# Full kernel, first version: gated cross-attention with int8-grid projections and an fp8-weight gated FFN, hand-synchronised over five engines

A Trainium2 kernel in raw Bass, reviewed for correctness before it was run.

## The reference

~~~python
import numpy as np
import jax
import jax.numpy as jnp
def _softmax(x, axis=-1):
    return jax.nn.softmax(x, axis=axis)
def _gelu(x):
    return jax.nn.gelu(x, approximate=True)
def _silu(x):
    return jax.nn.silu(x)
def _sigmoid(x):
    return jax.nn.sigmoid(x)
def _layernorm(x, axis=-1, eps=1e-05):
    m = jnp.mean(x, axis=axis, keepdims=True)
    v = jnp.var(x, axis=axis, keepdims=True)
    return (x - m) / jnp.sqrt(v + eps)
def _scatter_add(tgt, idx, src, axis=0):
    return tgt.at[idx].add(src)
def _segment_sum(src, seg, n):
    return jax.ops.segment_sum(src, seg, n)
kernel_name = 'mk_flamingo_gated_d1_seqx_r4_ab5aec'
def setup_inputs(seed: int=0):
    np.random.seed(seed)
    _w = jnp.asarray
    def _rec_inputs():
        import jax
        import jax.numpy as jnp
        _rk = jax.random.key(seed)
        x = -0.0003929 + 0.9999 * jax.random.normal(jax.random.fold_in(_rk, 1), (4, 512, 512), jnp.float32)
        _lenS = 512 - jax.random.randint(jax.random.fold_in(_rk, 7), (4,), 0, max(1, 512 // 4) + 1, jnp.int32)
        _lenS2 = 1024 - jax.random.randint(jax.random.fold_in(_rk, 8), (4,), 0, max(1, 1024 // 4) + 1, jnp.int32)
        _ctx_2048P = jax.random.normal(jax.random.fold_in(_rk, 11), (4, 16, 512), jnp.float32)
        _ctx_2048c = jax.random.dirichlet(jax.random.fold_in(_rk, 511), 0.3 * jnp.ones((16,), jnp.float32), (4, 1024))
        _ctx_2048t = jnp.einsum('bsk,bkd->bsd', _ctx_2048c, _ctx_2048P)
        _ctx_2048t = _ctx_2048t * jax.lax.rsqrt(jnp.mean(jnp.square(_ctx_2048t)) + 1e-12) * 0.953939
        ctx_2048 = -0.000514642 + 1.00011 * (_ctx_2048t + 0.3 * jax.random.normal(jax.random.fold_in(_rk, 611), (4, 1024, 512), jnp.float32))
        _g = jax.random.normal(jax.random.fold_in(_rk, 9001), (2, 1), jnp.float32)
        _g = jnp.sign(_g) * jnp.maximum(jnp.abs(_g), 1.0) + (_g == 0) * 1.0
        g_xattn = _g[0]
        g_ffn = _g[1]
        return (x, ctx_2048, g_xattn, g_ffn)
    x, ctx_2048, g_xattn, g_ffn = _rec_inputs()
    def _L0_xattn_setup():
        import jax, jax.numpy as jnp
        import numpy as np
        NUM_HEADS = 16
        def _qdq(x):
            s = jnp.maximum(jnp.max(jnp.abs(x), axis=-1, keepdims=True) / 127.0, 1e-08)
            return jnp.clip(jnp.round(x / s), -127.0, 127.0) * s
        key = jax.random.key(seed)
        ks = jax.random.split(key, 8)
        B, N, M, D = (2, 1024, 128, 512)
        w_std = 0.02
        return {'x': jax.random.normal(ks[0], (B, N, D), jnp.float32), 'cond': jax.random.normal(ks[1], (B, M, D), jnp.float32), 'wq': jax.random.normal(ks[2], (D, D), jnp.float32) * w_std, 'bq': jax.random.normal(ks[3], (D,), jnp.float32) * w_std, 'wkv': jax.random.normal(ks[4], (2 * D, D), jnp.float32) * w_std, 'bkv': jax.random.normal(ks[5], (2 * D,), jnp.float32) * w_std, 'wp': jax.random.normal(ks[6], (D, D), jnp.float32) * w_std, 'bp': jax.random.normal(ks[7], (D,), jnp.float32) * w_std}
    _L0_xattn_all = _L0_xattn_setup()
    _L0_xattn_in = {k: v for k, v in _L0_xattn_all.items() if k in ('wq', 'bq', 'wkv', 'bkv', 'wp', 'bp')}
    del _L0_xattn_all
    def _L0_ffn_setup():
        import jax, jax.numpy as jnp
        import numpy as np
        B, S, H, I = (1, 64, 512, 1536)
        def _quantized_matmul(x, w, scale):
            wq = w.astype(jnp.float8_e4m3fn).astype(x.dtype)
            y = jnp.einsum('bsi,io->bso', x, wq)
            return y * scale
        key = jax.random.key(seed)
        ks = jax.random.split(key, 7)
        return {'x': jax.random.normal(ks[0], (B, S, H), dtype=jnp.float32), 'gate_w': jax.random.normal(ks[1], (H, I), dtype=jnp.float32) * 0.02, 'up_w': jax.random.normal(ks[2], (H, I), dtype=jnp.float32) * 0.02, 'down_w': jax.random.normal(ks[3], (I, H), dtype=jnp.float32) * 0.02, 'gate_scale': jax.random.uniform(ks[4], (I,), dtype=jnp.float32, minval=0.5, maxval=1.5), 'up_scale': jax.random.uniform(ks[5], (I,), dtype=jnp.float32, minval=0.5, maxval=1.5), 'down_scale': jax.random.uniform(ks[6], (H,), dtype=jnp.float32, minval=0.5, maxval=1.5)}
    _L0_ffn_all = _L0_ffn_setup()
    _L0_ffn_in = {k: v for k, v in _L0_ffn_all.items() if k in ('gate_w', 'up_w', 'down_w', 'gate_scale', 'up_scale', 'down_scale')}
    del _L0_ffn_all
    return {'x': x, 'ctx_2048': ctx_2048, 'g_xattn': g_xattn, 'g_ffn': g_ffn, 'L0_xattn_wq': _L0_xattn_in['wq'], 'L0_xattn_bq': _L0_xattn_in['bq'], 'L0_xattn_wkv': _L0_xattn_in['wkv'], 'L0_xattn_bkv': _L0_xattn_in['bkv'], 'L0_xattn_wp': _L0_xattn_in['wp'], 'L0_xattn_bp': _L0_xattn_in['bp'], 'L0_ffn_gate_w': _L0_ffn_in['gate_w'], 'L0_ffn_up_w': _L0_ffn_in['up_w'], 'L0_ffn_down_w': _L0_ffn_in['down_w'], 'L0_ffn_gate_scale': _L0_ffn_in['gate_scale'], 'L0_ffn_up_scale': _L0_ffn_in['up_scale'], 'L0_ffn_down_scale': _L0_ffn_in['down_scale']}
def reference(x, ctx_2048, g_xattn, g_ffn, L0_xattn_wq, L0_xattn_bq, L0_xattn_wkv, L0_xattn_bkv, L0_xattn_wp, L0_xattn_bp, L0_ffn_gate_w, L0_ffn_up_w, L0_ffn_down_w, L0_ffn_gate_scale, L0_ffn_up_scale, L0_ffn_down_scale):
    import jax
    import jax.numpy as jnp
    def _L0_xattn_ref(x, cond, wq, bq, wkv, bkv, wp, bp):
        import jax, jax.numpy as jnp
        import numpy as np
        NUM_HEADS = 16
        def _qdq(x):
            s = jnp.maximum(jnp.max(jnp.abs(x), axis=-1, keepdims=True) / 127.0, 1e-08)
            return jnp.clip(jnp.round(x / s), -127.0, 127.0) * s
        B, N, C = x.shape
        M = cond.shape[1]
        H = NUM_HEADS
        Dh = C // H
        q = _qdq(x) @ _qdq(wq).T + bq
        kv = cond @ wkv.T + bkv
        k, v = jnp.split(kv, 2, axis=-1)
        q = q.reshape(B, N, H, Dh)
        k = k.reshape(B, M, H, Dh)
        v = v.reshape(B, M, H, Dh)
        scale = 1.0 / np.sqrt(Dh)
        attn = jax.nn.softmax(jnp.einsum('bnhd,bmhd->bhnm', q, k) * scale, axis=-1)
        o = jnp.einsum('bhnm,bmhd->bnhd', attn, v).reshape(B, N, C)
        out = _qdq(o) @ _qdq(wp).T + bp
        return out
    def _L0_ffn_ref(x, gate_w, up_w, down_w, gate_scale, up_scale, down_scale):
        import jax, jax.numpy as jnp
        import numpy as np
        B, S, H, I = (1, 64, 512, 1536)
        def _quantized_matmul(x, w, scale):
            wq = w.astype(jnp.float8_e4m3fn).astype(x.dtype)
            y = jnp.einsum('bsi,io->bso', x, wq)
            return y * scale
        gate = jax.nn.silu(_quantized_matmul(x, gate_w, gate_scale))
        up = _quantized_matmul(x, up_w, up_scale)
        fuse = gate * up
        return _quantized_matmul(fuse, down_w, down_scale)
    x = x + jnp.tanh(g_xattn[0]) * _L0_xattn_ref(_layernorm(x, axis=-1), ctx_2048, L0_xattn_wq, L0_xattn_bq, L0_xattn_wkv, L0_xattn_bkv, L0_xattn_wp, L0_xattn_bp)
    x = x + jnp.tanh(g_ffn[0]) * _L0_ffn_ref(_layernorm(x, axis=-1), L0_ffn_gate_w, L0_ffn_up_w, L0_ffn_down_w, L0_ffn_gate_scale, L0_ffn_up_scale, L0_ffn_down_scale)
    return x
_drawn_inputs = setup_inputs
def setup_inputs(seed=0):
    import zlib
    import numpy as np
    out = dict(_drawn_inputs(seed))
    spreads = {}
    factors = {'L0_xattn_wq': 8.0, 'L0_xattn_bq': 173.902, 'L0_xattn_bkv': 7.759, 'L0_xattn_bp': 3.729}
    for name, (base, spread) in spreads.items():
        noise = np.random.default_rng([zlib.crc32(name.encode()), seed]).standard_normal(out[name].shape)
        drawn = base * np.exp(spread * noise) if base else spread * noise
        out[name] = jnp.asarray(drawn.astype(out[name].dtype))
    for name, factor in factors.items():
        out[name] = (out[name] * factor).astype(out[name].dtype)
    return out
~~~

## The kernel

A first version; none has passed the check yet.

The kernel computes the whole gated block for four batches: layernorm, quantised Q and output projections, K/V with fp16 high/low pairs, 16-head softmax attention, and an FFN whose weights are rounded to the e4m3 grid on chip. Scores are made transposed from 96 stacked rows (khi·qhi + khi·qlo + klo·qhi). A 97th row carries the negated row maximum, so exp reads PSUM directly. PSUM is divided into rings per phase, large SBUF regions are shared by phases that do not overlap, and one semaphore per event is counted as batch × uses. Batch 0 is emitted apart from the loop so that weight rounding hides behind attention.

~~~python
from contextlib import ExitStack
import numpy as np
import concourse.bass as bass
from concourse import mybir
ALU = mybir.AluOpType
ACT = mybir.ActivationFunctionType
AX = mybir.AxisListType
F32 = mybir.dt.float32
F16 = mybir.dt.float16
BF16 = mybir.dt.bfloat16
I32 = mybir.dt.int32
P = 128
B, N, C = 4, 512, 512
M = 1024
H, DH = 16, 32
F = 1536
HG = P // DH
G = H // HG
CT, NT, MT, FT = C // P, N // P, M // P, F // P
SCALE = 1.0 / float(np.sqrt(DH))
EPS = 1e-5
ROUND = 1.5 * 2.0 ** 23
CMAX = 60000.0
A_RING = (0, 1, 2, 5, 6, 7)
A_K, A_SX, A_XT, A_Q, A_V = 0, 8, 9, 13, 17
A_USES = 25
S_RING = (0, 1, 2)
M_RING = (3, 4)
M_GROUP = HG * NT * 2 + 1
M_USES = G * M_GROUP
O_BANKS, DEN_BANK = (5, 6), 7
D_DEN, D_O, D_OQT, D_PROJ, D_X2T, D_GU, D_DOWN = 0, 1, 5, 9, 13, 17, 41
D_USES = 45
UNITS = G * MT
MAX_PLAN = (6, 6, 6, 5, 5, 4, 0, 0)
SHIFT_UNIT = 6
P_SLOTS = 8
CTX_CHUNK = 256
CHUNKS = M // CTX_CHUNK
WCH = 512
W_STEPS = 3 * (C * F // P // WCH)
STACK_DMAS = 6 * HG
D_FREES = 21
DVE_SETUP = 58
DVE_STEPS = 52
MAX0_PLAN = (0, 4, 6, 6, 6, 6, 4, 0)
def d_frees(u):
    return u + 1 if u < D_GU else D_GU + u - D_DOWN + 1
def m_pieces(plan, t):
    return range(sum(plan[:t]), sum(plan[:t + 1]))
class Steps:
    def __init__(self, eng, sem, per):
        self.eng, self.sem, self.per, self.n, self.b = eng, sem, per, 0, 0
    def batch(self, b):
        assert self.n in (0, self.per), self.n
        self.b, self.n = b, 0
    def mark(self, ins):
        ins.then_inc(self.sem, 1)
        self.n += 1
        return self.n
    def wait(self, n):
        self.eng.wait_ge(self.sem, self.b * self.per + n)
def build(nc, ctxT, x, wq, wkvT, wp, gate_w, up_w, down_w, bqT, bkT, bv, bp, gsT, usT, ds,
          g_x, g_f, out):
    with ExitStack() as ctx:
        def sb(name, shape, dt=F32):
            return ctx.enter_context(nc.sbuf_tensor(name, shape, dt))
        def sem(name):
            return ctx.enter_context(nc.semaphore(name))
        ps = ctx.enter_context(nc.psum_tensor("ps", [P, 8, 512], F32))
        identf = sb("identf", [P, P])
        identb = sb("identb", [P, P], BF16)
        onesf = sb("onesf", [P, P])
        zero = sb("zero", [P, 1])
        mhalf = sb("mhalf", [P, NT])
        esel = sb("esel", [P, G, DH])
        wkv_hi = sb("wkv_hi", [P, CT, 2 * C], F16)
        wkv_lo = sb("wkv_lo", [P, CT, 2 * C], F16)
        wqT = sb("wqT", [P, CT, C], BF16)
        wpT = sb("wpT", [P, CT, C], BF16)
        w_gate = sb("w_gate", [P, CT, F], F16)
        w_up = sb("w_up", [P, CT, F], F16)
        w_down = sb("w_down", [P, FT, C], F16)
        bv_bc = sb("bv_bc", [P, C])
        swp_bc = sb("swp_bc", [P, C])
        bp_bc = sb("bp_bc", [P, C])
        ds_bc = sb("ds_bc", [P, C])
        bq_c = sb("bq_c", [P, CT])
        bk_c = sb("bk_c", [P, CT])
        gs_c = sb("gs_c", [P, FT])
        us_c = sb("us_c", [P, FT])
        g_c = sb("g_c", [P, 2])
        tg_c = sb("tg_c", [P, 2])
        sw_q = sb("sw_q", [P, CT])
        sw_p = sb("sw_p", [P, CT])
        small = sb("small", [P, 64])
        cf = sb("cf", [P, CT, CTX_CHUNK])
        ctx_hi = sb("ctx_hi", [P, CT, M], F16)
        ctx_lo = sb("ctx_lo", [P, CT, M], F16)
        w_in = sb("w_in", [P, 2, WCH])
        w_mag = sb("w_mag", [P, 2, WCH])
        xres = sb("xres", [P, NT, C])
        xq = sb("xq", [P, NT, C], BF16)
        xqT = sb("xqT", [P, CT, N], BF16)
        vv = sb("vv", [P, MT, C])
        kst = sb("kst", [P, 2, HG, M], F16)
        qst = sb("qst", [P, 2, HG, N], F16)
        crow = sb("crow", [HG, 2, N], F16)
        mx = sb("mx", [P, HG, NT, 2])
        cm = sb("cm", [P, NT, HG])
        st6 = sb("st6", [P, NT, 6])
        mv = sb("mv", [P, NT, 2])
        rstd = sb("rstd", [P, NT])
        am = sb("am", [P, NT])
        sx = sb("sx", [P, NT])
        rs = sb("rs", [P, NT])
        rden = sb("rden", [P, NT, H])
        k_reg = sb("k_reg", [P, 2, CT * M], F16)
        q_reg = sb("q_reg", [P, 2, CT * N], F16)
        khi = k_reg[:, 0, :].rearrange("p (c m) -> p c m", c=CT)
        klo = k_reg[:, 1, :].rearrange("p (c m) -> p c m", c=CT)
        qhi = q_reg[:, 0, :].rearrange("p (c n) -> p c n", c=CT)
        qlo = q_reg[:, 1, :].rearrange("p (c n) -> p c n", c=CT)
        onrm = k_reg[:, 0, :].bitcast(F32).rearrange("p (t n) -> p t n", t=NT)
        x2 = onrm
        x2T = k_reg[:, 1, :].rearrange("p (s c n) -> p s c n", s=2, c=CT)
        tmp = q_reg[:, 0, :].bitcast(F32).rearrange("p (s n) -> p s n", s=2)
        fus = q_reg[:, 1, :].bitcast(F32).rearrange("p (s n) -> p s n", s=2)
        denT = tmp[:, 0, :]
        r1 = sb("r1", [P, 12, 512])
        prob = r1[:, 0:P_SLOTS, :]
        oT = r1[:, 8:12, :]
        xn = r1[:, 0:4, :]
        sx_bc = r1[:, 4, :]
        diag = r1[:, 5, :]
        qt = r1[:, 6:8, :]
        f2 = r1[:, :, :].rearrange("p a n -> p (a n)").bitcast(F16).rearrange(
            "p (s t n) -> p s t n", s=2, t=FT)
        wst = r1[:, 0:4, :]
        wkst = vv[:, :, :].rearrange("p (c a) n -> p c (a n)", c=CT)
        consts_in, wq_in, wp_in, wkv_in = sem("consts_in"), sem("wq_in"), sem("wp_in"), sem("wkv_in")
        pool_setup, dve_setup, act_setup, pe_setup = (sem("pool_setup"), sem("dve_setup"),
                                                      sem("act_setup"), sem("pe_setup"))
        w_loaded = [sem("w_loaded0"), sem("w_loaded1")]
        rows_set = sem("rows_set")
        w_magnitude, w_done, w_step = sem("w_magnitude"), sem("w_done"), sem("w_step")
        ctx_in, ctx_hi_done, ctx_ready = sem("ctx_in"), sem("ctx_hi_done"), sem("ctx_ready")
        x_in, x_read, x_biased, stored, x_done = (sem("x_in"), sem("x_read"), sem("x_biased"),
                                                  sem("stored"), sem("x_done"))
        a_full, a_free, a_hi = sem("a_full"), sem("a_free"), sem("a_hi")
        dve_step, var_ready, rstd_ready = sem("dve_step"), sem("var_ready"), sem("rstd_ready")
        qt_ready = sem("qt_ready")
        xq_ready, diag_ready = sem("xq_ready"), sem("diag_ready")
        stack_in = [sem("stack_in0"), sem("stack_in1")]
        m_full, m_free, cm_ready, crow_ready, shift_in = (
            sem("m_full"), sem("m_free"), sem("cm_ready"), sem("crow_ready"), sem("shift_in"))
        s_full, exp_done, p_used = sem("s_full"), sem("exp_done"), sem("p_used")
        o_full, o_out, den_out = sem("o_full"), sem("o_out"), sem("den_out")
        d_full, d_free, x2_hi, silu_done, fu_ready, f_hi, f_ready = (
            sem("d_full"), sem("d_free"), sem("x2_hi"), sem("silu_done"), sem("fu_ready"),
            sem("f_hi"), sem("f_ready"))
        def bank(n, rows=P, dt=F32):
            v = ps[0:rows, n, :]
            return v if dt == F32 else v.bitcast(dt)
        def a_bank(u):
            return A_RING[u % len(A_RING)]
        w_steps = []
        for src, dst in ((gate_w, w_gate), (up_w, w_up)):
            s = src.rearrange("(c p) f -> p c f", p=P)
            for c in range(CT):
                for k in range(F // WCH):
                    w_steps.append((s[:, c, k * WCH:(k + 1) * WCH], dst[:, c, k * WCH:(k + 1) * WCH]))
        s = down_w.rearrange("(c p) f -> p c f", p=P)
        for c in range(FT):
            w_steps.append((s[:, c, :], w_down[:, c, :]))
        assert len(w_steps) == W_STEPS
        def hi_count(b, n):
            return b * (8 + CT) + CT + n + 1
        block = ctx.enter_context(nc.Block())
        def batches(eng, body):
            body(0, True)
            with eng.Fori(1, B) as b:
                body(b, False)
        @block.sync
        def _(sp):
            sp.dma_start(wkst[:, 0:2, :], wkvT.rearrange("(c p) o -> p c o", p=P)[:, 0:2, :]).then_inc(wkv_in, 16)
            sp.dma_start(wkst[:, 2:4, :], wkvT.rearrange("(c p) o -> p c o", p=P)[:, 2:4, :]).then_inc(wkv_in, 16)
            for dst, src in ((bq_c[:, :], bqT), (bk_c[:, :], bkT), (gs_c[:, :], gsT), (us_c[:, :], usT),
                             (bv_bc[:, :], bv.partition_broadcast(P)), (bp_bc[:, :], bp.partition_broadcast(P)),
                             (ds_bc[:, :], ds.partition_broadcast(P)),
                             (g_c[:, 0:1], g_x.partition_broadcast(P)), (g_c[:, 1:2], g_f.partition_broadcast(P))):
                sp.dma_start(dst, src).then_inc(consts_in, 16)
            sp.dma_start(wst, wq.rearrange("(t p) c -> p t c", p=P)).then_inc(wq_in, 16)
            sp.wait_ge(dve_setup, 4 * 6)
            sp.dma_start(wst, wp.rearrange("(t p) c -> p t c", p=P)).then_inc(wp_in, 16)
            def body(b, first):
                if not first:
                    sp.wait_ge(stored, b * 16)
                sp.dma_start(xres[:, :, :], x[b].rearrange("(t p) c -> p t c", p=P)).then_inc(x_in, 16)
                for g in range(G):
                    sp.wait_ge(a_free, b * A_USES + A_Q + g + 1)
                    if not (first and g < 2):
                        sp.wait_ge(s_full, (b * G + g - 1) * MT * HG)
                    for j in range(HG):
                        rows = slice(j * DH, (j + 1) * DH)
                        for q4, (ksrc, qsrc) in enumerate(((khi, qhi), (khi, qlo), (klo, qhi))):
                            dst = slice(q4 * DH, (q4 + 1) * DH)
                            sp.dma_start(kst[dst, g % 2, j, :], ksrc[rows, g, :]).then_inc(stack_in[g % 2], 16)
                            sp.dma_start(qst[dst, g % 2, j, :], qsrc[rows, g, :]).then_inc(stack_in[g % 2], 16)
                sp.wait_ge(x_done, b * NT + NT)
                sp.dma_start(out[b].rearrange("(t p) c -> p t c", p=P), xres[:, :, :]).then_inc(stored, 16)
            batches(sp, body)
            sp.wait_ge(stored, B * 16)
        @block.gpsimd
        def _(pool):
            nc.gpsimd.memset(identf[:, :], 0.0).then_inc(pool_setup, 1)
            nc.gpsimd.memset(esel[:, :, :], 0.0).then_inc(pool_setup, 1)
            nc.gpsimd.memset(zero[:, :], 0.0).then_inc(pool_setup, 1)
            pool.dma_start(cf[:, :, :], ctxT[0].rearrange("(c p) m -> p c m", p=P)[:, :, 0:CTX_CHUNK]).then_inc(ctx_in, 16)
            pool.wait_ge(pool_setup, 1)
            nc.gpsimd.affine_select(out=identf[:, :], in_=identf[:, :], compare_op=ALU.not_equal, fill=1.0,
                                    base=0, pattern=[[-1, P]], channel_multiplier=1).then_inc(pool_setup, 1)
            nc.gpsimd.memset(onesf[:, :], 1.0).then_inc(pool_setup, 1)
            nc.gpsimd.memset(mhalf[:, :], -0.5).then_inc(pool_setup, 1)
            pool.wait_ge(pool_setup, 4)
            nc.gpsimd.tensor_copy(identb[:, :], identf[:, :]).then_inc(pool_setup, 1)
            def load_ctx(b, c):
                pool.dma_start(cf[:, :, :], ctxT[b].rearrange("(c p) m -> p c m", p=P)[
                    :, :, c * CTX_CHUNK:(c + 1) * CTX_CHUNK]).then_inc(ctx_in, 16)
            def split_ctx(b, c):
                n = b * CHUNKS + c + 1
                pool.wait_ge(ctx_in, n * 16)
                cols = slice(c * CTX_CHUNK, (c + 1) * CTX_CHUNK)
                nc.gpsimd.tensor_tensor(ctx_hi[:, :, cols], cf[:, :, :], zero[:, 0:1].unsqueeze(2).broadcast_to([P, CT, CTX_CHUNK]),
                                        ALU.add).then_inc(ctx_hi_done, 1)
                pool.wait_ge(ctx_hi_done, n)
                nc.gpsimd.tensor_tensor(ctx_lo[:, :, cols], cf[:, :, :], ctx_hi[:, :, cols],
                                        ALU.subtract).then_inc(ctx_ready, 1)
                pool.wait_ge(ctx_ready, n)
            def w_load(k):
                pool.dma_start(w_in[:, k % 2, :], w_steps[k][0]).then_inc(w_loaded[k % 2], 16)
            def body(b, first):
                for c in range(CHUNKS):
                    if c == 0 and not first:
                        pool.wait_ge(a_full, b * A_USES)
                    if not (first and c == 0):
                        load_ctx(b, c)
                    split_ctx(b, c)
                if first:
                    w_load(0)
                    w_load(1)
                    nc.gpsimd.memset(kst[96:97, :, :, :], 1.0).then_inc(rows_set, 1)
                    pool.wait_ge(rows_set, 1)
                    for g in range(G):
                        nc.gpsimd.memset(esel[:, g, g:g + 1], 1.0).then_inc(rows_set, 1)
                pool.wait_ge(var_ready, b * 2 + 1)
                nc.gpsimd.tensor_tensor(rstd[:, :], mv[:, :, 1], mhalf[:, :], ALU.pow).then_inc(rstd_ready, 1)
                for t in range(NT):
                    pool.wait_ge(x_read, b * NT + t + 1)
                    if first and t == 0:
                        pool.wait_ge(act_setup, 2)
                    nc.gpsimd.tensor_tensor(xres[:, t, :], xres[:, t, :], bp_bc[:, :], ALU.add).then_inc(x_biased, 1)
                if first:
                    for k in range(W_STEPS):
                        pool.wait_ge(w_magnitude, k + 1)
                        nc.gpsimd.tensor_tensor(w_in[:, k % 2, :], w_in[:, k % 2, :], w_mag[:, k % 2, :],
                                                ALU.add).then_inc(w_step, 1)
                        pool.wait_ge(w_step, k + 1)
                        nc.gpsimd.tensor_tensor(w_steps[k][1], w_in[:, k % 2, :], w_mag[:, k % 2, :],
                                                ALU.subtract).then_inc(w_done, 1)
                        if k + 2 < W_STEPS:
                            pool.wait_ge(w_done, k + 1)
                            w_load(k + 2)
                pool.wait_ge(var_ready, b * 2 + 2)
                nc.gpsimd.tensor_tensor(rstd[:, :], mv[:, :, 1], mhalf[:, :], ALU.pow).then_inc(rstd_ready, 1)
                for i in range(FT):
                    pool.wait_ge(f_hi, b * FT + i + 1)
                    nc.gpsimd.tensor_tensor(f2[:, 1, i, :], fus[:, i % 2, :], f2[:, 0, i, :],
                                            ALU.subtract).then_inc(f_ready, 1)
            batches(pool, body)
        @block.scalar
        def _(act):
            act.wait_ge(wkv_in, 32)
            for c in range(CT):
                nc.scalar.copy(wkv_hi[:, c, :], wkst[:, c, :]).then_inc(a_hi, 1)
            act.wait_ge(consts_in, 9 * 16)
            nc.scalar.activation(tg_c[:, :], g_c[:, :], ACT.Tanh).then_inc(act_setup, 1)
            act.wait_ge(act_setup, 1)
            nc.scalar.activation(bp_bc[:, :], bp_bc[:, :], ACT.Copy, scale=tg_c[:, 0:1]).then_inc(act_setup, 1)
            nc.scalar.activation(ds_bc[:, :], ds_bc[:, :], ACT.Copy, scale=tg_c[:, 1:2]).then_inc(act_setup, 1)
            act.wait_ge(pe_setup, 3)
            nc.scalar.activation(swp_bc[:, :], bank(2), ACT.Copy, scale=tg_c[:, 0:1]).then_inc(act_setup, 1)
            def send_shifts(b, g):
                act.wait_ge(crow_ready, b * G + g + 1)
                act.dma_start(qst[96:97, g % 2, :, :], crow[0:HG, g % 2, :]).then_inc(shift_in, 16)
            def body(b, first):
                for u in range(A_K, A_K + 8):
                    ct, half = u // 2, u % 2
                    act.wait_ge(a_full, b * A_USES + u + 1)
                    nc.scalar.activation(khi[:, ct, half * 512:(half + 1) * 512], bank(a_bank(u)), ACT.Identity,
                                         bias=bk_c[:, ct:ct + 1]).then_inc(a_hi, 1)
                for ct in range(CT):
                    act.wait_ge(qt_ready, b * CT + ct + 1)
                    nc.scalar.activation(qhi[:, ct, :], qt[:, ct % 2, :], ACT.Identity,
                                         bias=bq_c[:, ct:ct + 1]).then_inc(a_hi, 1)
                send_shifts(b, 0)
                for u in range(UNITS):
                    g, t = divmod(u, MT)
                    if u >= 2:
                        act.wait_ge(p_used, b * UNITS + u - 1)
                    for j in range(HG):
                        i = u * HG + j
                        act.wait_ge(s_full, b * UNITS * HG + i + 1)
                        nc.scalar.activation(prob[:, i % P_SLOTS, :], bank(S_RING[i % 3]), ACT.Exp,
                                             scale=SCALE).then_inc(exp_done, 1)
                    if t == 1 and g > 0:
                        act.wait_ge(o_full, b * G + g)
                        nc.scalar.copy(oT[:, g - 1, :], bank(O_BANKS[(g - 1) % 2])).then_inc(o_out, 1)
                    if t == SHIFT_UNIT and g + 1 < G:
                        send_shifts(b, g + 1)
                act.wait_ge(p_used, (b + 1) * UNITS)
                nc.scalar.copy(denT, bank(DEN_BANK)).then_inc(den_out, 1)
                nc.scalar.copy(oT[:, G - 1, :], bank(O_BANKS[(G - 1) % 2])).then_inc(o_out, 1)
                for c in range(CT):
                    u = D_X2T + c
                    act.wait_ge(d_full, b * D_USES + u + 1)
                    nc.scalar.copy(x2T[:, 0, c, :], bank(u % 8)).then_inc(x2_hi, 1)
                def f_split(i):
                    act.wait_ge(fu_ready, b * FT + i + 1)
                    nc.scalar.copy(f2[:, 0, i, :], fus[:, i % 2, :]).then_inc(f_hi, 1)
                for i in range(FT):
                    u = D_GU + 2 * i
                    act.wait_ge(d_full, b * D_USES + u + 1)
                    if i >= 2:
                        act.wait_ge(fu_ready, b * FT + i - 1)
                    nc.scalar.activation(tmp[:, i % 2, :], bank(u % 8), ACT.Silu,
                                         scale=gs_c[:, i:i + 1]).then_inc(silu_done, 1)
                    if i >= 1:
                        f_split(i - 1)
                f_split(FT - 1)
            batches(act, body)
        @block.vector
        def _(dve):
            step = Steps(dve, dve_step, DVE_STEPS)
            setup = [0]
            def chain(ins):
                ins.then_inc(dve_setup, 1)
                setup[0] += 1
                dve.wait_ge(dve_setup, setup[0])
            def quantise_weight(dst_scale, t, rows):
                w = wst[:, t, :]
                chain(nc.vector.tensor_reduce(small[:, 0:1], w, AX.X, ALU.max, apply_absolute_value=True))
                chain(nc.vector.tensor_scalar(dst_scale[:, t:t + 1], small[:, 0:1], 1.0 / 127.0, 1e-8, ALU.mult, ALU.max))
                chain(nc.vector.reciprocal(small[:, 1:2], dst_scale[:, t:t + 1]))
                chain(nc.vector.tensor_scalar(w, w, small[:, 1:2], 127.0, ALU.mult, ALU.min))
                chain(nc.vector.tensor_scalar(w, w, -127.0, ROUND, ALU.max, ALU.add))
                chain(nc.vector.tensor_scalar(rows[:, t, :], w, -ROUND, None, ALU.add))
            dve.wait_ge(wq_in, 16)
            for t in range(CT):
                quantise_weight(sw_q, t, xq)
            dve.wait_ge(a_hi, CT)
            for c in range(CT):
                chain(nc.vector.tensor_tensor(wkv_lo[:, c, :], wkst[:, c, :], wkv_hi[:, c, :], ALU.subtract))
            dve.wait_ge(pe_setup, 1)
            chain(nc.vector.tensor_copy(wqT[:, :, :].rearrange("p (a c) n -> p a c n", a=2),
                                        ps[:, 0:2, :].bitcast(BF16).rearrange("p a (c n) -> p a c n", c=2)))
            dve.wait_ge(wp_in, 16)
            for t in range(CT):
                quantise_weight(sw_p, t, xq)
            dve.wait_ge(pool_setup, 5)
            for t in range(CT):
                chain(nc.vector.tensor_scalar(diag[:, t * P:(t + 1) * P], identf[:, :], sw_p[:, t:t + 1], None, ALU.mult))
            dve.wait_ge(pe_setup, 2)
            chain(nc.vector.tensor_copy(wpT[:, :, :].rearrange("p (a c) n -> p a c n", a=2),
                                        ps[:, 0:2, :].bitcast(BF16).rearrange("p a (c n) -> p a c n", c=2)))
            assert setup[0] == DVE_SETUP, setup[0]
            dve.wait_ge(act_setup, 4)
            w_next = [0]
            def w_magnitudes():
                k = w_next[0]
                if k == W_STEPS:
                    return
                w_next[0] += 1
                dve.wait_ge(w_loaded[k % 2], 16 * (k // 2 + 1))
                if k >= 2:
                    dve.wait_ge(w_done, k - 1)
                nc.vector.tensor_scalar(w_mag[:, k % 2, :].bitcast(I32), w_in[:, k % 2, :].bitcast(I32),
                                        0x7F800000, None, ALU.bitwise_and).then_inc(dve_setup, 1)
                dve.wait_ge(dve_setup, DVE_SETUP + k + 1)
                nc.vector.tensor_scalar(w_mag[:, k % 2, :], w_mag[:, k % 2, :], 2.0 ** -6, 1.5 * 2.0 ** 20,
                                        ALU.max, ALU.mult).then_inc(w_magnitude, 1)
            def scales(src):
                for t in range(NT):
                    n = step.mark(nc.vector.tensor_reduce(am[:, t:t + 1], src[:, t, :], AX.X, ALU.max,
                                                          apply_absolute_value=True))
                step.wait(n)
                n = step.mark(nc.vector.tensor_scalar(sx[:, :], am[:, :], 1.0 / 127.0, 1e-8, ALU.mult, ALU.max))
                step.wait(n)
                return step.mark(nc.vector.reciprocal(rs[:, :], sx[:, :]))
            def to_integers(src):
                n1 = [step.mark(nc.vector.tensor_scalar(src[:, t, :], src[:, t, :], rs[:, t:t + 1], 127.0,
                                                        ALU.mult, ALU.min)) for t in range(NT)]
                n2 = []
                for t in range(NT):
                    step.wait(n1[t])
                    n2.append(step.mark(nc.vector.tensor_scalar(src[:, t, :], src[:, t, :], -127.0, ROUND,
                                                                ALU.max, ALU.add)))
                for t in range(NT):
                    step.wait(n2[t])
                    nc.vector.tensor_scalar(xq[:, t, :], src[:, t, :], -ROUND, None, ALU.add).then_inc(xq_ready, 1)
            def layernorm(b, k, dst, after):
                for t in range(NT):
                    after(t)
                    n = step.mark(nc.vector.bn_stats(st6[:, t, :], xres[:, t, :]))
                step.wait(n)
                nc.vector.memset(small[:, 8:9], 0.0)
                for t in range(NT):
                    m = step.mark(nc.vector.bn_aggr(mv[:, t, :], st6[:, t, :]))
                step.wait(m)
                nc.vector.tensor_scalar(mv[:, :, 1], mv[:, :, 1], EPS, None, ALU.add).then_inc(var_ready, 1)
                dve.wait_ge(rstd_ready, b * 2 + k + 1)
                return [nc.vector.tensor_scalar(dst[:, t, :], xres[:, t, :], mv[:, t, 0:1], rstd[:, t:t + 1],
                                                ALU.subtract, ALU.mult) for t in range(NT)]
            def piece_max(b, g, i):
                u = g * M_GROUP + i
                j, t, half = i // (NT * 2), i // 2 % NT, i % 2
                dve.wait_ge(m_full, b * M_USES + u + 1)
                nc.vector.tensor_reduce(mx[:, j, t, half:half + 1], bank(M_RING[u % 2]), AX.X,
                                        ALU.max).then_inc(m_free, 1)
            def shifts(b, g):
                u = g * M_GROUP + M_GROUP - 1
                dve.wait_ge(m_free, (b * G + g + 1) * (M_GROUP - 1))
                n = step.mark(nc.vector.tensor_tensor(
                    cm[:, :, :].rearrange("p t j -> p j t"), mx[:, :, :, 0], mx[:, :, :, 1], ALU.max))
                step.wait(n)
                nc.vector.tensor_scalar(cm[:, :, :], cm[:, :, :], CMAX, -CMAX, ALU.min,
                                        ALU.max).then_inc(cm_ready, 1)
                dve.wait_ge(m_full, b * M_USES + u + 1)
                nc.vector.tensor_scalar(crow[0:HG, g % 2, :], bank(M_RING[u % 2], HG), -1.0, None,
                                        ALU.mult).then_inc(crow_ready, 1)
            def body(b, first):
                step.batch(b)
                dve.wait_ge(x_in, b * 16 + 16)
                ins = layernorm(b, 0, xn, lambda t: None)
                for t in range(NT):
                    ins[t].then_inc(x_read, 1)
                dve.wait_ge(x_read, b * NT + NT)
                n = scales(xn)
                for t in range(NT):
                    nc.vector.tensor_scalar(diag[:, t * P:(t + 1) * P], identf[:, :], sx[:, t:t + 1], None,
                                            ALU.mult).then_inc(diag_ready, 1)
                step.wait(n)
                to_integers(xn)
                if first:
                    for _ in range(4):
                        w_magnitudes()
                for u in range(A_K, A_K + 8):
                    ct, half = u // 2, u % 2
                    cols = slice(half * 512, (half + 1) * 512)
                    dve.wait_ge(a_hi, hi_count(b, u))
                    nc.vector.scalar_tensor_tensor(out=klo[:, ct, cols], in0=bank(a_bank(u)), scalar=bk_c[:, ct:ct + 1],
                                                   in1=khi[:, ct, cols], op0=ALU.add, op1=ALU.subtract).then_inc(a_free, 1)
                u = A_SX
                dve.wait_ge(a_full, b * A_USES + u + 1)
                nc.vector.tensor_copy(sx_bc, bank(a_bank(u))).then_inc(a_free, 1)
                for c in range(CT):
                    u = A_XT + c
                    dve.wait_ge(a_full, b * A_USES + u + 1)
                    nc.vector.tensor_copy(xqT[:, c, :], bank(a_bank(u), dt=BF16)[:, 0:N]).then_inc(a_free, 1)
                dve.wait_ge(a_free, b * A_USES + A_SX + 1)
                for ct in range(CT):
                    u = A_Q + ct
                    dve.wait_ge(a_full, b * A_USES + u + 1)
                    if ct >= 2:
                        dve.wait_ge(a_free, b * A_USES + u - 1)
                    nc.vector.scalar_tensor_tensor(
                        out=qt[:, ct % 2, :], in0=bank(a_bank(u)), scalar=sw_q[:, ct:ct + 1], in1=sx_bc,
                        op0=ALU.mult, op1=ALU.mult).then_inc(qt_ready, 1)
                    dve.wait_ge(a_hi, hi_count(b, 8 + ct))
                    nc.vector.scalar_tensor_tensor(out=qlo[:, ct, :], in0=qt[:, ct % 2, :], scalar=bq_c[:, ct:ct + 1],
                                                   in1=qhi[:, ct, :], op0=ALU.add, op1=ALU.subtract).then_inc(a_free, 1)
                for mt in range(MT):
                    u = A_V + mt
                    dve.wait_ge(a_full, b * A_USES + u + 1)
                    nc.vector.tensor_tensor(vv[:, mt, :], bank(a_bank(u)), bv_bc[:, :], ALU.add).then_inc(a_free, 1)
                    for i in m_pieces(MAX0_PLAN, mt):
                        piece_max(b, 0, i)
                shifts(b, 0)
                for u in range(UNITS):
                    g, t = divmod(u, MT)
                    if g + 1 < G:
                        for i in m_pieces(MAX_PLAN, t):
                            piece_max(b, g + 1, i)
                        if t == SHIFT_UNIT:
                            shifts(b, g + 1)
                    if first:
                        w_magnitudes()
                dve.wait_ge(d_full, b * D_USES + D_DEN + 1)
                for t in range(NT):
                    m = nc.vector.reciprocal(rden[:, t, :].rearrange("p (g j) -> p g j", g=G),
                                             bank(D_DEN)[:, t * P:(t + 1) * P].rearrange("p (j r) -> p r j", j=HG)[:, 0:G, :])
                    if t == NT - 1:
                        m.then_inc(d_free, 1)
                dve.wait_ge(d_free, b * D_FREES + 1)
                for t in range(NT):
                    u = D_O + t
                    dve.wait_ge(d_full, b * D_USES + u + 1)
                    nc.vector.tensor_tensor(onrm[:, t, :].rearrange("p (h d) -> p h d", h=H),
                                            bank(u % 8).rearrange("p (h d) -> p h d", h=H),
                                            rden[:, t, :].unsqueeze(2).broadcast_to([P, H, DH]),
                                            ALU.mult).then_inc(d_free, 1)
                dve.wait_ge(d_free, b * D_FREES + D_O + NT)
                n = scales(onrm)
                step.wait(n)
                to_integers(onrm)
                for c in range(CT):
                    u = D_OQT + c
                    dve.wait_ge(d_full, b * D_USES + u + 1)
                    nc.vector.tensor_copy(xqT[:, c, :], bank(u % 8, dt=BF16)[:, 0:N]).then_inc(d_free, 1)
                dve.wait_ge(x_biased, b * NT + NT)
                x1_steps = []
                for t in range(NT):
                    u = D_PROJ + t
                    dve.wait_ge(d_full, b * D_USES + u + 1)
                    if t >= 2:
                        step.wait(x1_steps[t - 2])
                    nc.vector.scalar_tensor_tensor(out=tmp[:, t % 2, :], in0=bank(u % 8), scalar=sx[:, t:t + 1],
                                                   in1=swp_bc[:, :], op0=ALU.mult, op1=ALU.mult).then_inc(d_free, 1)
                    dve.wait_ge(d_free, b * D_FREES + u + 1)
                    x1_steps.append(step.mark(nc.vector.tensor_tensor(xres[:, t, :], xres[:, t, :], tmp[:, t % 2, :],
                                                                      ALU.add)))
                ins = layernorm(b, 1, x2, lambda t: step.wait(x1_steps[t]))
                for t in range(NT):
                    ins[t].then_inc(xq_ready, 1)
                for c in range(CT):
                    u = D_X2T + c
                    dve.wait_ge(x2_hi, b * CT + c + 1)
                    nc.vector.tensor_tensor(x2T[:, 1, c, :], bank(u % 8), x2T[:, 0, c, :],
                                            ALU.subtract).then_inc(d_free, 1)
                for i in range(FT):
                    u = D_GU + 2 * i + 1
                    dve.wait_ge(d_full, b * D_USES + u + 1)
                    dve.wait_ge(silu_done, b * FT + i + 1)
                    if i >= 2:
                        dve.wait_ge(f_ready, b * FT + i - 1)
                    m = nc.vector.scalar_tensor_tensor(out=fus[:, i % 2, :], in0=bank(u % 8), scalar=us_c[:, i:i + 1],
                                                       in1=tmp[:, i % 2, :], op0=ALU.mult, op1=ALU.mult)
                    m.then_inc(fu_ready, 1)
                dve.wait_ge(fu_ready, b * FT + FT)
                for t in range(NT):
                    u = D_DOWN + t
                    dve.wait_ge(d_full, b * D_USES + u + 1)
                    if t >= 2:
                        dve.wait_ge(x_done, b * NT + t - 1)
                    m = nc.vector.tensor_tensor(tmp[:, t % 2, :], bank(u % 8), ds_bc[:, :], ALU.mult)
                    m.then_inc(d_free, 1)
                    dve.wait_ge(d_free, b * D_FREES + d_frees(u))
                    nc.vector.tensor_tensor(xres[:, t, :], xres[:, t, :], tmp[:, t % 2, :], ALU.add).then_inc(x_done, 1)
            batches(dve, body)
        @block.tensor
        def _(pe):
            def turn(out, rows, last=None):
                for k, r in enumerate(rows):
                    ident = identf if r.dtype == F32 else identb
                    mm = nc.tensor.transpose(out[:, k * P:(k + 1) * P], r, ident[:, :])
                if last is not None:
                    mm.then_inc(last, 1)
                return mm
            def turn_weights():
                for c in range(CT):
                    out = bank(c // 2, dt=BF16)[:, (c % 2) * C:(c % 2 + 1) * C]
                    mm = turn(out, [xq[:, t, c * P:(c + 1) * P] for t in range(CT)])
                mm.then_inc(pe_setup, 1)
            pe.wait_ge(pool_setup, 7)
            pe.wait_ge(dve_setup, 24)
            turn_weights()
            pe.wait_ge(dve_setup, 53)
            turn_weights()
            pe.wait_ge(dve_setup, 57)
            for t in range(CT):
                mm = nc.tensor.matmul(bank(2)[:, t * P:(t + 1) * P], onesf[:, :], diag[:, t * P:(t + 1) * P],
                                      start=True, stop=True)
            mm.then_inc(pe_setup, 1)
            pe.wait_ge(dve_setup, DVE_SETUP)
            pe.wait_ge(act_setup, 4)
            def pair(out, terms, last):
                for k, (l, r) in enumerate(terms):
                    mm = nc.tensor.matmul(out, l, r, start=(k == 0), stop=(k == len(terms) - 1))
                mm.then_inc(last, 1)
            def a_wait(b, u):
                if u >= len(A_RING):
                    pe.wait_ge(a_free, b * A_USES + u - len(A_RING) + 1)
            def m_wait(b, u):
                u -= 2
                if u < 0:
                    return
                g, i = divmod(u, M_GROUP)
                if i == M_GROUP - 1:
                    pe.wait_ge(crow_ready, b * G + g + 1)
                else:
                    pe.wait_ge(m_free, (b * G + g) * (M_GROUP - 1) + i + 1)
            def piece(b, g, i):
                u = g * M_GROUP + i
                j, t, half = i // (NT * 2), i // 2 % NT, i % 2
                if i == 0:
                    pe.wait_ge(stack_in[g % 2], (b * 2 + g // 2 + 1) * STACK_DMAS * 16)
                m_wait(b, u)
                nc.tensor.matmul(bank(M_RING[u % 2]), qst[0:96, g % 2, j, t * P:(t + 1) * P],
                                 kst[0:96, g % 2, j, half * 512:(half + 1) * 512], start=True, stop=True
                                 ).then_inc(m_full, 1)
            def turn_shifts(b, g):
                u = g * M_GROUP + M_GROUP - 1
                m_wait(b, u)
                pe.wait_ge(cm_ready, b * G + g + 1)
                for t in range(NT):
                    mm = nc.tensor.transpose(bank(M_RING[u % 2], HG)[:, t * P:(t + 1) * P], cm[:, t, :], identf[:, :])
                mm.then_inc(m_full, 1)
            def scores(b, u):
                g, t = divmod(u, MT)
                if t == 0:
                    pe.wait_ge(shift_in, 16 * (b * G + g + 1))
                for j in range(HG):
                    i = u * HG + j
                    if i >= 3:
                        pe.wait_ge(exp_done, b * UNITS * HG + i - 2)
                    nc.tensor.matmul(bank(S_RING[i % 3]), kst[0:97, g % 2, j, t * P:(t + 1) * P],
                                     qst[0:97, g % 2, j, :], start=True, stop=True).then_inc(s_full, 1)
            def values(b, u):
                g, t = divmod(u, MT)
                pe.wait_ge(exp_done, b * UNITS * HG + (u + 1) * HG)
                if t == 0 and g >= 2:
                    pe.wait_ge(o_out, b * G + g - 1)
                for j in range(HG):
                    h = g * HG + j
                    mm = nc.tensor.matmul(ps[j * DH:(j + 1) * DH, O_BANKS[g % 2], :],
                                          vv[:, t, h * DH:(h + 1) * DH], prob[:, (u * HG + j) % P_SLOTS, :],
                                          start=(t == 0), stop=(t == MT - 1))
                if t == MT - 1:
                    mm.then_inc(o_full, 1)
                for j in range(HG):
                    mm = nc.tensor.matmul(ps[j * DH:(j + 1) * DH, DEN_BANK, :], esel[:, g, :],
                                          prob[:, (u * HG + j) % P_SLOTS, :],
                                          start=(u == 0), stop=(u == UNITS - 1))
                mm.then_inc(p_used, 1)
            def d_wait(b, u):
                u -= 8
                if u < 0:
                    return
                if D_GU <= u < D_DOWN:
                    pe.wait_ge(fu_ready, b * FT + (u - D_GU) // 2 + 1)
                else:
                    pe.wait_ge(d_free, b * D_FREES + d_frees(u))
            def body(b, first):
                if not first:
                    pe.wait_ge(d_free, b * D_FREES)
                pe.wait_ge(ctx_ready, (b + 1) * CHUNKS)
                for u in range(A_K, A_K + 8):
                    ct, half = u // 2, u % 2
                    a_wait(b, u)
                    o, m = slice(ct * P, (ct + 1) * P), slice(half * 512, (half + 1) * 512)
                    pair(bank(a_bank(u)), [t for k in range(CT) for t in (
                        (wkv_hi[:, k, o], ctx_hi[:, k, m]), (wkv_hi[:, k, o], ctx_lo[:, k, m]),
                        (wkv_lo[:, k, o], ctx_hi[:, k, m]))], a_full)
                a_wait(b, A_SX)
                pe.wait_ge(diag_ready, (b + 1) * NT)
                for t in range(NT):
                    mm = nc.tensor.matmul(bank(a_bank(A_SX))[:, t * P:(t + 1) * P], onesf[:, :],
                                          diag[:, t * P:(t + 1) * P], start=True, stop=True)
                mm.then_inc(a_full, 1)
                pe.wait_ge(xq_ready, b * 3 * NT + NT)
                for c in range(CT):
                    a_wait(b, A_XT + c)
                    turn(bank(a_bank(A_XT + c), dt=BF16), [xq[:, t, c * P:(c + 1) * P] for t in range(NT)], a_full)
                pe.wait_ge(a_free, b * A_USES + A_XT + CT)
                for ct in range(CT):
                    a_wait(b, A_Q + ct)
                    pair(bank(a_bank(A_Q + ct)), [(wqT[:, k, ct * P:(ct + 1) * P], xqT[:, k, :])
                                                  for k in range(CT)], a_full)
                for mt in range(MT):
                    a_wait(b, A_V + mt)
                    m = slice(mt * P, (mt + 1) * P)
                    pair(bank(a_bank(A_V + mt)), [t for k in range(CT) for t in (
                        (ctx_hi[:, k, m], wkv_hi[:, k, C:2 * C]), (ctx_lo[:, k, m], wkv_hi[:, k, C:2 * C]),
                        (ctx_hi[:, k, m], wkv_lo[:, k, C:2 * C]))], a_full)
                    for i in m_pieces(MAX0_PLAN, mt):
                        piece(b, 0, i)
                turn_shifts(b, 0)
                pe.wait_ge(a_free, (b + 1) * A_USES)
                if first:
                    pe.wait_ge(rows_set, 1 + G)
                for u in range(UNITS):
                    g, t = divmod(u, MT)
                    scores(b, u)
                    if g + 1 < G:
                        for i in m_pieces(MAX_PLAN, t):
                            piece(b, g + 1, i)
                        if t == SHIFT_UNIT:
                            turn_shifts(b, g + 1)
                    if u >= 1:
                        values(b, u - 1)
                values(b, UNITS - 1)
                pe.wait_ge(den_out, b + 1)
                turn(bank(D_DEN), [denT[:, t * P:(t + 1) * P] for t in range(NT)], d_full)
                pe.wait_ge(o_out, (b + 1) * G)
                for t in range(NT):
                    turn(bank(D_O + t), [oT[:, g, t * P:(t + 1) * P] for g in range(G)], d_full)
                pe.wait_ge(xq_ready, b * 3 * NT + 2 * NT)
                for c in range(CT):
                    d_wait(b, D_OQT + c)
                    turn(bank((D_OQT + c) % 8, dt=BF16), [xq[:, t, c * P:(c + 1) * P] for t in range(NT)], d_full)
                pe.wait_ge(d_free, b * D_FREES + D_OQT + CT)
                for t in range(NT):
                    d_wait(b, D_PROJ + t)
                    pair(bank((D_PROJ + t) % 8), [(xqT[:, k, t * P:(t + 1) * P], wpT[:, k, :])
                                                  for k in range(CT)], d_full)
                pe.wait_ge(xq_ready, b * 3 * NT + 3 * NT)
                for c in range(CT):
                    d_wait(b, D_X2T + c)
                    turn(bank((D_X2T + c) % 8), [x2[:, t, c * P:(c + 1) * P] for t in range(NT)], d_full)
                pe.wait_ge(d_free, b * D_FREES + D_X2T + CT)
                for i in range(FT):
                    for k, w in enumerate((w_gate, w_up)):
                        u = D_GU + 2 * i + k
                        if first and i % (WCH // P) == 0:
                            pe.wait_ge(w_done, (k * CT + CT - 1) * (F // WCH) + i // (WCH // P) + 1)
                        d_wait(b, u)
                        pair(bank(u % 8), [(w[:, c, i * P:(i + 1) * P], x2T[:, s, c, :])
                                           for c in range(CT) for s in range(2)], d_full)
                for t in range(NT):
                    u = D_DOWN + t
                    d_wait(b, u)
                    for i in range(FT):
                        if t == 0:
                            if first:
                                pe.wait_ge(w_done, 2 * CT * (F // WCH) + i + 1)
                            pe.wait_ge(f_ready, b * FT + i + 1)
                        for s in range(2):
                            mm = nc.tensor.matmul(bank(u % 8), f2[:, s, i, t * P:(t + 1) * P], w_down[:, i, :],
                                                  start=(i == 0 and s == 0), stop=(i == FT - 1 and s == 1))
                    mm.then_inc(d_full, 1)
            batches(pe, body)
def kernel(**inputs):
    import concourse.bacc as bacc
    from concourse.bass_utils import run_bass_kernel_spmd
    a = {k: np.asarray(v) for k, v in inputs.items()}
    cols = lambda v: v.reshape(-1, P).T
    laid = {
        "ctxT": a["ctx_2048"].transpose(0, 2, 1),
        "x": a["x"],
        "wq": a["L0_xattn_wq"],
        "wkvT": a["L0_xattn_wkv"].T,
        "wp": a["L0_xattn_wp"],
        "gate_w": a["L0_ffn_gate_w"],
        "up_w": a["L0_ffn_up_w"],
        "down_w": a["L0_ffn_down_w"],
        "bqT": cols(a["L0_xattn_bq"]),
        "bkT": cols(a["L0_xattn_bkv"][:C]),
        "bv": a["L0_xattn_bkv"][C:],
        "bp": a["L0_xattn_bp"],
        "gsT": cols(a["L0_ffn_gate_scale"]),
        "usT": cols(a["L0_ffn_up_scale"]),
        "ds": a["L0_ffn_down_scale"],
        "g_x": a["g_xattn"],
        "g_f": a["g_ffn"],
    }
    nc = bacc.Bacc("TRN2", target_bir_lowering=False, num_devices=1)
    arrays, args = {}, {}
    for name, v in laid.items():
        v = np.ascontiguousarray(v)
        arrays[f"in_{name}"] = v
        args[name] = nc.dram_tensor(f"in_{name}", v.shape, mybir.dt.from_np(v.dtype), kind="ExternalInput").ap()
    out = nc.dram_tensor("out", (B, N, C), F32, kind="ExternalOutput").ap()
    build(nc, out=out, **args)
    r = run_bass_kernel_spmd(nc, [arrays], core_ids=[0])
    return r.results[0]["out"]
~~~

## The check

The check is the build for the chip, then a run in the instruction-level simulator with its race detector on. The run must end, and the outputs must be finite and agree with the reference within bounds. The ways it can end:

A. it passes
B. a data race: two accesses to the same memory (SBUF, PSUM or DRAM) that nothing orders, a PSUM bank conflict among them
C. a semaphore race: a wait that different increments can meet, or an increment or clear that is not ordered with a wait and can change what the wait sees
D. deadlock or hang: instructions wait on each other for ever, whether the build finds the cycle, the simulator stops, or the run times out
E. NaN or inf turns up in an output or on the way
F. wrong values: finite, but they differ from the reference by more than the check allows
G. a read of memory that was never written or still holds another tile's data, or an access out of bounds
H. the build refuses the kernel: no space, an operand or instruction that the hardware rules do not allow, or a check of the builder such as low-precision accumulation
I. the chip stops the program with an error

## The review, before the run

**SBUF space.** The tensors add up to about 209,700 bytes per partition. The Trainium skill's SBUF page gives about 208 KiB (212,992) usable, so it fits with roughly 3 KB spare. `ps` takes all eight PSUM banks.

**Counts per batch.**
- `a_full`/`a_free`: 8 K + 1 + 4 + 4 + 8 = 25 = `A_USES`, freed by the Vector engine in use order.
- `d_free`: 1+4+4+4+4+4 = 21 = `D_FREES`. Gate/up banks are freed through `fu_ready`, which follows `silu_done`.
- `dve_step`: 16 layernorm + 12 scales + 16 integers + 4 shifts + 4 residual = 52.
- `dve_setup`: 24+4+1+24+4+1 = 58. The waits at 24, 53 and 57 land on the right instructions.
- `MAX_PLAN` and `MAX0_PLAN` both sum to 32. `w_magnitudes` runs 4 + 32 = 36 = `W_STEPS` times.

**PSUM.**
- The A ring waits on use u−6, the S ring on `exp_done` i−2, and the M ring on `m_free` or `crow_ready` of u−2. `M_GROUP` = 33 is odd, and both sides use `u % 2` on the running index.
- K and X2T banks are read first by Scalar, then by Vector after `a_hi`/`x2_hi`, never together.
- O bank reuse waits `o_out >= b*G+g-1`, the copy of group g−2.
- Four accumulation groups share an O bank, and four share the DEN bank. Each has its own 32-partition quadrant, which the Trainium skill's PSUM page treats as independent zero regions.

**Shared SBUF regions.**
- `r1`: exp writes `prob` only after `pe.wait_ge(a_free, (b+1) * A_USES)`, so xn, sx_bc, diag and qt are finished. `f2` overwrites prob and oT after PE has read them. The next xn follows Vector's four `d_full` waits on the down product.
- `k_reg`/`q_reg`: the stacking DMAs finish before PE passes `stack_in`, long before onrm, denT or x2T are written.
- kst/qst slot: SP waits `s_full, (b * G + g - 1) * MT * HG`, so group g−2 is finished. That also prevents a later group from filling `stack_in` early.
- Row 96 and crow: the previous shift DMA was awaited by PE, for row 96 before the `s_full` that Scalar has already seen, for crow before the `m_full` that Vector waits for.
- `w_in`/`w_mag`, `cf`, `tmp`, `fus`, `qt`: each reuse waits on its last reader.
- `mhalf`: `pool_setup` 7 → PE → `pe_setup` → Vector → `var_ready` orders it.

**Semaphore races.** Each compute semaphore has one incrementing engine. DMA semaphores have one transfer in flight or are awaited at the full total (`consts_in` 144, `wkv_in` 32, `stack_in` 384 per group).

**Deadlock.** At unit (g,6) Scalar does its four exps before waiting `crow_ready`. PE issues `turn_shifts` after those scores. Vector needs only `m_full` and, in batch 0, Pool's `w_loaded` and `w_done`, which depend on nothing later. `values(u-1)` after `scores(u)` matches Scalar's wait for `values(u-2)`. No cycle was found.

**Uninitialised reads.** kst row 96 and esel are guarded by `rows_set`. All 128 DEN rows are written because esel has 32 columns. Only the written part of each bf16 bank is read.

**Numerics.** Adding 1.5·2^20·2^e gives a step of 2^(e−3), with a floor of 2^−9, which is e4m3. The int8 rounding multiplies by a reciprocal instead of dividing, so only near-ties can flip. The fp16 shift cancels between numerator and denominator. Head and channel layouts agree, including `"p (j r) -> p r j"` for the denominators.

**Least trust.** `act.dma_start(qst[96:97, g % 2, :, :], crow[0:HG, g % 2, :])` pairs a [1,4,512] destination with a [4,512] source. Element counts and order match, but a builder that insists on equal shapes would refuse it. Next come fp32 matmuls with output at partition 96, `ALU.pow` on GpSimd, and the simulator's Silu. The Trainium skill's TensorE page allows column tiles at 0/32/64/96. No line shown contradicts any of these.

A 0.54, B 0.07, C 0.04, D 0.05, E 0.02, F 0.08, G 0.03, H 0.15, I 0.02

Forecast: A.

## The result

The version passed the check.

## Why

There is one run of one version, and it passed. No earlier try and no run with a part left out is shown, so the reasons below come from reading the code. Every "would" and "could" below is not run.

**kst/qst slots.** SP refills slot `g % 2` only after `sp.wait_ge(s_full, (b * G + g - 1) * MT * HG)`. For batch 0, group 2, that is 32 score matmuls, which is all of group 0, the slot's last user. With `g - 2` the wait would be 0, and the stacking DMAs would overwrite rows that PE still reads.

**Max ring.** Each group uses 33 slots of a two-bank ring, 32 pieces and one transpose of the maxima. Banks come from `M_RING[u % 2]` on the running `u`, and `m_wait` looks back two uses: use 33 waits for piece 31 and use 34 waits for `crow_ready`. Taking the bank from `i % 2` would put use 32 and use 33 in the same bank. The wait two uses back would not cover that. The `shift_in` wait in `scores`, which follows `crow_ready` and precedes the next group's pieces, would still keep a piece from overwriting unread maxima.

**Gate/up banks.** Vector gives no `d_free` for these 24 uses, so `d_wait` branches to `fu_ready`. For use 17 the ordinary formula `d_frees` gives 17 + 17 − 41 + 1 = −6. Without the branch, the wait on that use, made by use 25, would in the later batches ask for a value already met, so it would not keep PE from writing a bank still being read. The Silu read is covered too, because Vector waits for `silu_done` before the instruction that raises `fu_ready`.

**`a_hi`.** Scalar raises it four times in setup and twelve times per batch, and `hi_count` is `b * (8 + CT) + CT + n + 1`. Dropping the lone `CT` would let Vector read `khi` up to four steps too early.

**prob and f2 in r1.** Eight slots hold two units of four heads. `act.wait_ge(p_used, b * UNITS + u - 1)` releases a slot once unit u−2 has been used. `f2` covers the whole region, but its first write follows the projection, which follows the transposes of `oT`.

**Shared accumulation banks.** The O and DEN groups stay open across many matmuls. Each head writes `j * DH` to `(j + 1) * DH`, its own 32-partition quadrant, so one head's `start` leaves the other three sums alone. No other matmul writes those banks while they are open.

**Numerics.** The 97th row adds the same negated maximum to numerator and denominator, so its fp16 rounding cancels. Three of the four fp16 products are kept; the dropped `klo`·`qlo` is second order. Weight rounding has step 2^(e−3) with floor 2^−9, which is the e4m3 grid. Int8 scaling multiplies by a reciprocal where the reference divides; the result shows that any differing choices stay within the bounds.

**The DMA into row 96.** The [1, 4, 512] destination with the [4, 512] source was accepted, and the finished values agree. That answers the review's main doubt.

The evidence does not settle how close the outputs came to the bounds, nor which waits are redundant.

## On a chip

The pass leaves open whether the chip's Exp, Silu and Tanh, and GpSimd's `ALU.pow`, come close enough to the simulator's to stay within the bounds; for Exp and each batch's first `ALU.pow`, a small difference before an int8 rounding can change the integer chosen. This rests on the code; no chip run is shown.

## The review in hindsight

The forecast was right. What decided it was matching counts to waits with numbers: 25 `a_full`/`a_free` uses, 21 `d_free`, 52 `dve_step`, 58 `dve_setup`, then each ring's distance, and the observation that SP's `s_full` wait also keeps a later group from filling `stack_in` early. The chain found for `mhalf` through `pool_setup`, PE, `pe_setup` and `var_ready` holds as well.

The place it trusted least was a question of builder acceptance, not of ordering, and the review said that element counts and order match. The build took it.

There are two real gaps. The line "`w_in`/`w_mag`, `cf`, `tmp`, `fus`, `qt`: each reuse waits on its last reader" quotes no wait, so a reader must redo it; the lines exist, for example `pool.wait_ge(w_done, k + 1)` before `w_load(k + 2)`. The gate/up banks got one sentence, although the separate branch in `d_wait` is what protects them, since `d_frees` runs there from −6 to 17, and PE has already waited for 17.

## What to carry to other kernels

In a hand-synchronised kernel, write down increments per trip for every semaphore and compare them with the multiplier in each wait, setup increments included. Where a ring mixes uses freed by different events, evaluate the wait formula at each boundary use, because a wrong branch can give a target that is already met. For several accumulation groups left open in one PSUM bank, each opened with its own `start`, check that each keeps to its own 32-partition quadrant.
